# A change to a kernel

A Trainium2 kernel in Tile for eight cores. Each change is traced through the code before it is run; then its result is given, and at the end why.

## The inputs

From the reference program:

~~~python
kernel_name = 'mk_decoder_postln_d1_seqx_r8_aa621c'
~~~

The reference program's inputs, by name, type and shape, before any split over the cores:

~~~text
x: bfloat16 [64, 64, 256]
ctx_1024: bfloat16 [64, 64, 128]
fside_BxSx2_0: bfloat16 [64, 64, 2]
L0_attn_Wq: bfloat16 [256, 256]
L0_attn_bq: bfloat16 [256]
L0_attn_Wk: bfloat16 [256, 256]
L0_attn_bk: bfloat16 [256]
L0_attn_Wv: bfloat16 [256, 256]
L0_attn_bv: bfloat16 [256]
L0_attn_Wo: bfloat16 [256, 256]
L0_attn_bo: bfloat16 [256]
L0_xattn_Wq: bfloat16 [256, 256]
L0_xattn_Wkv: bfloat16 [128, 512]
L0_xattn_Wout: bfloat16 [256, 256]
L0_xattn_bout: bfloat16 [256]
L0_ffn_w_gate: bfloat16 [1024, 256]
L0_ffn_w_up: bfloat16 [1024, 256]
L0_ffn_w_down: bfloat16 [256, 1024]
~~~

## The kernel

This version passes the check below. Parts that the changes do not touch are left out, as marked.

~~~python
import math
import ml_dtypes
import numpy as np
from concourse import mybir
from concourse.kernels.custom_comms.operand import get_peer_info
from concourse.libnrt import PhysicalAddress, logical_to_physical_core_id
BF = mybir.dt.bfloat16
F32 = mybir.dt.float32
ACT = mybir.ActivationFunctionType
ALU = mybir.AluOpType
SH = ("core_a", "core_b", "hbm")
def input_shard_spec():
# ... lines 13 to 17 left out
def _const_tables():
    p = np.arange(128)
    ident = np.eye(128, dtype=np.float32)
    start = 2 ** (-(2 ** (-(math.log2(16) - 3))))
# ... lines 22 to 24 left out
    bias = np.zeros((128, 8, 64), np.float32)
    for pair in range(8):
        for par in range(2):
            rows = slice(64 * par, 64 * par + 64)
            kk = k[rows][:, None]
            bias[rows, pair, :] = np.where(kk <= q[None, :], -4 * slopes[2 * pair + par] * (q[None, :] - kk), -1e5)
    mask = np.zeros((128, 8), np.float32)
    for par in range(2):
        mask[:, par] = (p // 16) % 2 == par
    for c in range(4):
        mask[:, 2 + c] = (p // 8) % 4 == c
    ones_s = np.zeros((128, 32), np.float32)
    ones_s[:64, :16] = 1
    ones_s[64:, 16:] = 1
    ones_x = np.zeros((128, 2, 32), np.float32)
    for ab in range(2):
        ones_x[:64, ab, 16 * ab : 16 * ab + 8] = 1
        ones_x[64:, ab, 16 * ab + 8 : 16 * ab + 16] = 1
    avg = np.full((128, 128), 1.0 / 256, np.float32)
    cm = np.zeros((128, 2, 256), np.float32)
    for ft in range(2):
        cm[:, ft, :] = -1.0 / 256
        cm[p, ft, ft * 128 + p] += 1.0
    sel = np.zeros((128, 2, 128), np.float32)
    for a in range(2):
        for h in range(2):
            for t in range(2):
                cols = np.arange(128) % 8 == a * 4 + h * 2 + t
                sel[a * 2 + h, 0, cols] = 1.0
                sel[4 + a * 2 + h, 1, cols] = -1.0 if t == 0 else 1.0
    one = np.concatenate([ident, mask, bias.reshape(128, 512)], axis=1).astype(ml_dtypes.bfloat16)
    two = np.concatenate(
        [ones_s, ones_x.reshape(128, 64), avg, cm.reshape(128, 512), sel.reshape(128, 256)], axis=1
    ).astype(ml_dtypes.bfloat16)
    small = np.zeros((128, 8), np.float32)
    small[:, 0:6] = mask[:, 0:6]
    small[:, 6] = 1e-5
    return one, two, small
def kernel(tc, ins, outs):
# ... lines 64 to 72 left out
    halves = range(2)
    with tc.sbuf_pool(name="sb", bufs=1) as sb, tc.sbuf_pool(name="wk", bufs=2) as wk, tc.psum_pool(
        name="ps", bufs=1
    ) as ps:
        def unit(name):
            return ps.tile([128, 2, 512], F32, name=name, tag="u", bufs=4)
        xT = sb.tile([128, 2, 512], BF, name="xT")
        wqT = sb.tile([128, 2, 256], BF, name="wqT")
        wkT = sb.tile([128, 2, 256], BF, name="wkT")
        wvT = sb.tile([128, 2, 256], BF, name="wvT")
        cT = sb.tile([128, 1, 512], BF, name="cT")
        wxoT = sb.tile([128, 2, 256], BF, name="wxoT")
        wgT = sb.tile([128, 2, 1024], BF, name="wgT")
        wuT = sb.tile([128, 2, 1024], BF, name="wuT")
        wdT = sb.tile([128, 8, 256], BF, name="wdT")
        one = sb.tile([128, 648], BF, name="one")
        two = sb.tile([128, 992], BF, name="two")
        small = sb.tile([128, 8], F32, name="small")
        pos = sb.tile([128, 4, 2], BF, name="pos")
        wo = sb.tile([128, 2, 256], BF, name="wo")
        wxq = sb.tile([128, 2, 256], BF, name="wxq")
        wkv = sb.tile([128, 1, 512], BF, name="wkv")
        bcol = sb.tile([128, 4, 2], BF, name="bcol")
        nc.scalar.dma_start(out=pos[:], in_=f2d.rearrange("(i p) a -> p i a", p=128))
        nc.scalar.dma_start(out=small[:], in_=small_d[:, :])
        nc.scalar.dma_start(out=bcol[:, 0, :], in_=ins["L0_attn_bq"].rearrange("(t p) -> p t", p=128))
        nc.scalar.dma_start(out=one[:], in_=one_d[:, :])
        nc.sync.dma_start_transpose(xT[:], x2d)
        nc.sync.dma_start_transpose(wqT[:], ins["L0_attn_Wq"][:, :])
        nc.sync.dma_start_transpose(wkT[:], ins["L0_attn_Wk"][:, :])
        nc.sync.dma_start_transpose(wvT[:], ins["L0_attn_Wv"][:, :])
        nc.sync.dma_start(out=two[:], in_=two_d[:, :])
        nc.sync.dma_start(out=wkv[:, 0, :], in_=ins["L0_xattn_Wkv"][:, :])
        nc.sync.dma_start_transpose(cT[:], c2d)
        nc.sync.dma_start(out=wo[:], in_=ins["L0_attn_Wo"].rearrange("(t p) o -> p t o", p=128))
        nc.sync.dma_start(out=wxq[:], in_=ins["L0_xattn_Wq"].rearrange("(t p) o -> p t o", p=128))
        nc.sync.dma_start_transpose(wxoT[:], ins["L0_xattn_Wout"][:, :])
        nc.sync.dma_start_transpose(wgT[:], ins["L0_ffn_w_gate"][:, :])
        nc.sync.dma_start_transpose(wuT[:], ins["L0_ffn_w_up"][:, :])
        nc.sync.dma_start_transpose(wdT[:], ins["L0_ffn_w_down"][:, :])
        for i, nm in enumerate(["L0_attn_bv", "L0_attn_bo", "L0_xattn_bout"]):
            nc.gpsimd.dma_start(out=bcol[:, 1 + i, :], in_=ins[nm].rearrange("(t p) -> p t", p=128))
        ident = one[:, 0:128]
        bmask = one[:, 128:136]
        abias = one[:, 136:648].rearrange("p (t r q) -> p t r q", t=2, r=4)
        ones_s = two[:, 0:32]
        ones_x = two[:, 32:96].rearrange("p (a c) -> p a c", a=2)
        avg = two[:, 96:224]
        cm = two[:, 224:736].rearrange("p (t o) -> p t o", t=2)
        sel = two[:, 736:992].rearrange("p (c o) -> p c o", c=2)
        eps = small[:, 6:7]
        warm = sb.tile([128, 512], BF, name="warm")
        nc.vector.memset(warm[:], 0.0)
        vbd = [sb.tile([128, 4, 8, 32], BF, name=f"vbd{h}") for h in halves]
        vx = [sb.tile([128, 4, 768], BF, name=f"vx{h}") for h in halves]
        brow = sb.tile([128, 2, 256], BF, name="brow")
        onesr = sb.tile([128, 256], BF, name="onesr")
        mhalf = sb.tile([128, 2], F32, name="mhalf")
        nc.vector.memset(vbd[0][:], 0.0)
        nc.vector.memset(vbd[1][:], 0.0)
        nc.vector.memset(brow[:], 0.0)
        nc.gpsimd.memset(onesr[:], 1.0)
        nc.gpsimd.memset(mhalf[:], -0.5)
        for h in halves:
            nc.gpsimd.memset(vx[h][:], 0.0)
        pw = unit("pw")
        for i in range(11):
            nc.tensor.matmul(pw[:, i % 2, :], warm[:, 0:128], warm[:], start=True, stop=True)
        ang = sb.tile([128, 4, 2, 4], F32, name="ang")
        an1 = sb.tile([128, 32], F32, name="an1")
        trg = sb.tile([128, 4, 8], BF, name="trg")
        a3 = ang[:, :, 1, :].rearrange("p i (a h) -> p i a h", a=2)
        nc.vector.tensor_copy(a3[:, :, :, 0], pos[:])
        nc.vector.tensor_scalar(a3[:, :, :, 1], pos[:], 0.01, None, op0=ALU.mult)
        nc.vector.tensor_scalar(ang[:, :, 0, :], ang[:, :, 1, :], math.pi / 2, None, op0=ALU.add)
        angf = ang[:].rearrange("p i c a -> p (i c a)")
        MAGIC = 12582912.0
        nc.vector.tensor_scalar(an1[:], angf, 1.0 / (2 * math.pi), MAGIC, op0=ALU.mult, op1=ALU.add)
        nc.vector.tensor_scalar(an1[:], an1[:], MAGIC, -2 * math.pi, op0=ALU.subtract, op1=ALU.mult)
        nc.vector.tensor_tensor(angf, angf, an1[:], op=ALU.add)
        nc.vector.tensor_scalar(angf, angf, math.pi, -math.pi, op0=ALU.min, op1=ALU.max)
        nc.scalar.activation(trg[:].rearrange("p i c -> p (i c)"), angf, ACT.Sin)
        tc.keep_in_program_order(nc.scalar.preload_act_table_set("natural_log_exp_and_others"))
        qT = [sb.tile([128, 2, 256], BF, name=f"qT{h}") for h in halves]
        kbd = [sb.tile([128, 2, 4, 2, 64], BF, name=f"kbd{h}") for h in halves]
        kxbd = [sb.tile([128, 2, 4, 4, 64], BF, name=f"kxbd{h}") for h in halves]
        qr = [sb.tile([128, 2, 256], BF, name=f"qr{h}") for h in halves]
        x1T = [sb.tile([128, 2, 256], BF, name=f"x1T{h}") for h in halves]
        x2T = [sb.tile([128, 2, 256], BF, name=f"x2T{h}") for h in halves]
        cs = sb.tile([128, 2, 512], BF, name="cs")
# ... lines 163 to 252 stand in the diff
            a = w2.rearrange("p t (f c) -> p t f c", c=2)
            b = w.rearrange("p t (f c) -> p t f c", c=2)
            nc.gpsimd.tensor_copy(a[:, :, :, 0], b[:, :, :, 1])
# ... lines 256 to 541 stand in the diff
            for h in range(2):
                tl = slice(2 * h, 2 * h + 2)
                for arm in tc.SwitchCoreId([mybir.EngineType.Pool, mybir.EngineType.SP], n=256):
                    rank = arm.logical % 8
                    base = arm.logical - rank
                    root = PhysicalAddress.from_phys(logical_to_physical_core_id(base, arm.node_id_4), node_id=arm.node_id_4)
                    if rank:
                        pa = PhysicalAddress.from_phys(int(arm) % 128, node_id=arm.node_id_4)
                        peer = get_peer_info(pa, root)
                        cc.remote_dma(
                            every[:, rank, tl, :],
                            mine[:, tl, :],
                            remote_sem=cc.sems[h],
                            pid=peer.peer_pid,
                            routing_id=peer.peer_routing_id,
                            dma_engine_mask=peer.peer_dma_mask,
                        )
                    else:
                        if h == 0:
                            cc.wait_entry_barrier(synchronizes=[every[:]])
                        total = 0
                        for r in range(1, 8):
                            pa = PhysicalAddress.from_phys(
                                logical_to_physical_core_id(base + r, arm.node_id_4), node_id=arm.node_id_4
                            )
                            total += bin(get_peer_info(pa, root).peer_dma_mask).count("1")
                        cc.wait_inc(cc.sems[h], total, acquire=[every[:, 1:8, tl, :]])
                        nc.sync.dma_start(out=out_v[:, 0, tl, :], in_=mine[:, tl, :])
                        for i in (2 * h, 2 * h + 1):
                            nc.sync.dma_start(out=out_v[:, 1:8, i, :], in_=every[:, 1:8, i, :])
~~~

## The check

Each version is built for the chip and then run in the instruction-level simulator with its race detector on. The run must end, and the outputs must be finite and agree with the reference within bounds. A version can fail by a data race, a semaphore race, a deadlock, NaN or inf, wrong values, a read of memory that it has not written, or a refusal by the build. The simulator fills memory that was never written with NaN and refuses most reads of bytes that still belong to an earlier tile. Tile gives a tile its slot at its first write; tiles of one tag take their slots in the order in which the code first writes them, while other ready work may be reordered; a deadlock over slots is found when the kernel is built.

## Change 1, to the kernel above

~~~diff
--- before.py
+++ after.py
@@ -163,90 +163,8 @@
         woc = sb.tile([128, 2, 256], BF, name="woc")
         wxoc = sb.tile([128, 2, 256], BF, name="wxoc")
         mine = sb.tile([128, 4, 256], BF, name="mine")
-        def proj_qk(h):
-            pq = unit("pq")
-            pk = unit("pk")
-            for w, pp in ((wqT, pq), (wkT, pk)):
-                for ft in range(2):
-                    for kt in range(2):
-                        nc.tensor.matmul(
-                            pp[:, ft, 0:256],
-                            w[:, kt, 128 * ft : 128 * ft + 128],
-                            xT[:, kt, 256 * h : 256 * h + 256],
-                            start=kt == 0,
-                            stop=kt == 1,
-                        )
-            for ft in range(2):
-                nc.vector.tensor_scalar(qT[h][:, ft, :], pq[:, ft, 0:256], bcol[:, 0, ft : ft + 1], None, op0=ALU.add)
-            kc = wk.tile([128, 2, 256], BF, name="kc")
-            nc.scalar.activation(kc[:], pk[:, :, 0:256], ACT.Copy)
-            for par in range(2):
-                nc.vector.tensor_scalar(
-                    kbd[h][:, :, :, par, :],
-                    kc[:].rearrange("p t (b s) -> p t b s", b=4),
-                    small[:, par : par + 1],
-                    None,
-                    op0=ALU.mult,
-                )
-        def proj_v(h):
-            pv = unit("pv")
-            for b in range(4):
-                t0 = 256 * h + 64 * b
-                for kt in range(2):
-                    for par in range(2):
-                        nc.tensor.matmul(
-                            pv[64 * par : 64 * par + 64, 0, 128 * b : 128 * b + 128],
-                            xT[:, kt, t0 : t0 + 64],
-                            wvT[:, kt, :].rearrange("p (r z c) -> p r z c", z=2, c=16)[:, :, par, :],
-                            start=kt == 0,
-                            stop=kt == 1,
-                        )
-            for par in range(2):
-                nc.vector.tensor_copy(
-                    vbd[h][64 * par : 64 * par + 64, :, :, 16 * par : 16 * par + 16],
-                    pv[64 * par : 64 * par + 64, 0, :].rearrange("p (b r c) -> p b r c", b=4, c=16),
-                )
-        def prep_wo():
-            pw = unit("pwo")
-            for it in range(2):
-                for ot in range(2):
-                    nc.tensor.matmul(
-                        pw[:, 0, 256 * it : 256 * it + 256],
-                        wo[:, ot, 128 * it : 128 * it + 128],
-                        cm[:, ot, :],
-                        start=ot == 0,
-                        stop=ot == 1,
-                    )
-            nc.vector.tensor_copy(woc[:].rearrange("p t o -> p (t o)"), pw[:, 0, :])
-            for kt in range(2):
-                nc.tensor.matmul(pw[0:1, 1, 0:256], bcol[:, 1, kt : kt + 1], woc[:, kt, :], start=kt == 0, stop=False)
-            for kt in range(2):
-                nc.tensor.matmul(pw[0:1, 1, 0:256], bcol[:, 2, kt : kt + 1], cm[:, kt, :], start=False, stop=kt == 1)
-            for kt in range(2):
-                nc.tensor.matmul(pw[0:1, 1, 256:512], bcol[:, 3, kt : kt + 1], cm[:, kt, :], start=kt == 0, stop=kt == 1)
-            nc.vector.tensor_copy(brow[0:1, :, :].rearrange("p t o -> p (t o)"), pw[0:1, 1, :])
-        def prep_wxo():
-            pw = unit("pwx")
-            for it in range(2):
-                for ot in range(2):
-                    nc.tensor.matmul(
-                        pw[:, 0, 256 * it : 256 * it + 256],
-                        wxoT[:, ot, 128 * it : 128 * it + 128],
-                        cm[:, ot, :],
-                        start=ot == 0,
-                        stop=ot == 1,
-                    )
-            nc.vector.tensor_copy(wxoc[:].rearrange("p t o -> p (t o)"), pw[:, 0, :])
-        def prep_cs():
-            trT = sb.tile([8, 512], BF, name="trT")
-            pt = unit("ptr")
-            for i in range(4):
-                nc.tensor.matmul(pt[0:8, 0, 128 * i : 128 * i + 128], trg[:, i, :], ident, start=True, stop=True)
-            nc.vector.tensor_copy(trT[:], pt[0:8, 0, :])
-            pc = unit("pc")
-            for c in range(2):
-                nc.tensor.matmul(pc[:, c, :], sel[0:8, c, :], trT[:], start=True, stop=True)
-            nc.scalar.activation(cs[:], pc[:], ACT.Copy)
+        gt = [sb.tile([128, 8, 256], BF, name=f"gt{h}") for h in halves]
+        trT = sb.tile([8, 512], BF, name="trT")
         wk2 = sb.tile([128, 1, 256], BF, name="wk2")
         wxq2 = sb.tile([128, 2, 256], BF, name="wxq2")
         def swap_pairs(w2, w):
@@ -256,286 +174,399 @@
             nc.gpsimd.tensor_copy(a[:, :, :, 1], b[:, :, :, 0])
         swap_pairs(wk2[:], wkv[:, :, 0:256])
         swap_pairs(wxq2[:], wxq[:])
-        def rope(dst, pq, h, eng):
-            t1 = wk.tile([128, 2, 256], BF, name="t1")
-            t2 = wk.tile([128, 2, 256], BF, name="t2")
-            for t, c in ((t1, 0), (t2, 1)):
-                nc.vector.tensor_tensor(
-                    t[:],
-                    pq[:, c, :].rearrange("p (t s) -> p t s", t=2),
-                    cs[:, c, 256 * h : 256 * h + 256].unsqueeze(1).broadcast_to([128, 2, 256]),
-                    op=ALU.mult,
-                )
-            eng.tensor_tensor(dst[:], t1[:], t2[:], op=ALU.add)
-        def cross_k(h):
-            pp = unit("pkx")
-            for c, w in ((0, wkv), (1, wk2)):
+        ops = {}
+        R = {}
+        def op(eng, name, *deps):
+            def add(fn):
+                ops[name] = (eng, deps, fn)
+                return fn
+            return add
+        def mm(out, lhsT, rhs, first, last):
+            nc.tensor.matmul(out, lhsT, rhs, start=first, stop=last, skip_group_check=True)
+        def two_col(ap):
+            return ap.rearrange("p (t s) -> p t s", t=2)
+        @op("P", "tr")
+        def _():
+            pt = R["tr"] = unit("ptr")
+            for i in range(4):
+                mm(pt[0:8, 0, 128 * i : 128 * i + 128], trg[:, i, :], ident, True, True)
+        @op("A", "trT", "tr")
+        def _():
+            nc.scalar.activation(trT[:], R["tr"][0:8, 0, :], ACT.Copy)
+        @op("P", "pc", "trT")
+        def _():
+            pc = R["pc"] = unit("pc")
+            for c in range(2):
+                mm(pc[:, c, :], sel[0:8, c, :], trT[:], True, True)
+        @op("A", "cs", "pc")
+        def _():
+            nc.scalar.activation(cs[:], R["pc"][:], ACT.Copy)
+        def centred(name, w, wc):
+            @op("P", name)
+            def _():
+                pw = R[name] = unit("pw" + name)
+                for it in range(2):
+                    for ot in range(2):
+                        mm(pw[:, 0, 256 * it : 256 * it + 256], w[:, ot, 128 * it : 128 * it + 128], cm[:, ot, :], ot == 0, ot == 1)
+            @op("V", name + "c", name)
+            def _():
+                nc.vector.tensor_copy(wc[:].rearrange("p t o -> p (t o)"), R[name][:, 0, :])
+        centred("wo", wo, woc)
+        centred("wx", wxoT, wxoc)
+        @op("P", "br", "woc")
+        def _():
+            pb = R["br"] = unit("pbr")
+            for kt in range(2):
+                mm(pb[0:1, 0, 0:256], bcol[:, 1, kt : kt + 1], woc[:, kt, :], kt == 0, False)
+            for kt in range(2):
+                mm(pb[0:1, 0, 0:256], bcol[:, 2, kt : kt + 1], cm[:, kt, :], False, kt == 1)
+            for kt in range(2):
+                mm(pb[0:1, 0, 256:512], bcol[:, 3, kt : kt + 1], cm[:, kt, :], kt == 0, kt == 1)
+        @op("V", "brc", "br")
+        def _():
+            nc.vector.tensor_copy(brow[0:1, :, :].rearrange("p t o -> p (t o)"), R["br"][0:1, 0, :])
+        def half_ops(h):
+            H = "AB"[h]
+            tok = slice(256 * h, 256 * h + 256)
+            def hop(eng, name, *deps):
+                return op(eng, H + name, *[d[1:] if d[0] == "*" else H + d for d in deps])
+            r = {}
+            for nm, w in (("q", wqT), ("k", wkT)):
+                @hop("P", nm)
+                def _(nm=nm, w=w):
+                    pp = r[nm] = unit("p" + nm)
+                    for ft in range(2):
+                        for kt in range(2):
+                            mm(pp[:, ft, 0:256], w[:, kt, 128 * ft : 128 * ft + 128], xT[:, kt, tok], kt == 0, kt == 1)
+            @hop("V", "qe", "q")
+            def _():
                 for ft in range(2):
-                    nc.tensor.matmul(
-                        pp[:, c, 256 * ft : 256 * ft + 256],
-                        w[:, 0, 128 * ft : 128 * ft + 128],
-                        cT[:, 0, 256 * h : 256 * h + 256],
-                        start=True,
-                        stop=True,
-                    )
-            kr = wk.tile([128, 2, 256], BF, name="kr")
-            rope(kr, pp, h, nc.gpsimd)
-            for c in range(4):
-                nc.gpsimd.tensor_scalar(
-                    kxbd[h][:, :, :, c, :],
-                    kr[:].rearrange("p t (b s) -> p t b s", b=4),
-                    small[:, 2 + c : 3 + c],
-                    None,
-                    op0=ALU.mult,
-                )
-        def cross_v(h):
-            pv = unit("pvx")
-            for b in range(4):
-                t0 = 256 * h + 64 * b
+                    nc.vector.tensor_scalar(qT[h][:, ft, :], r["q"][:, ft, 0:256], bcol[:, 0, ft : ft + 1], None, op0=ALU.add)
+            @hop("A", "kc", "k")
+            def _():
+                kc = r["kc"] = wk.tile([128, 2, 256], BF, name="kc")
+                nc.scalar.activation(kc[:], r["k"][:, :, 0:256], ACT.Copy)
+            @hop("V", "kb", "kc")
+            def _():
                 for par in range(2):
-                    nc.tensor.matmul(
-                        pv[64 * par : 64 * par + 64, 0, 128 * b : 128 * b + 128],
-                        cT[:, 0, t0 : t0 + 64],
-                        wkv[:, 0, 256:512].rearrange("p (r z c) -> p r z c", z=2, c=8)[:, :, par, :],
-                        start=True,
-                        stop=True,
-                    )
-            for par in range(2):
-                nc.vector.tensor_copy(
-                    vx[h][64 * par : 64 * par + 64, :, :].rearrange("p b (q c) -> p b q c", c=48)[:, :, :, 8 * par : 8 * par + 8],
-                    pv[64 * par : 64 * par + 64, 0, :].rearrange("p (b q c) -> p b q c", b=4, c=8),
-                )
-        def normalize(pol):
-            ln = wk.tile([128, 512], F32, name="ln")
-            nc.scalar.activation(ln[:], pol[:, 1, :], ACT.Ln)
-            r = wk.tile([128, 512], F32, name="r")
-            nc.scalar.activation(r[:], ln[:], ACT.Exp, scale=-1.0)
-            at = wk.tile([128, 2, 256], BF, name="at")
-            nc.vector.tensor_tensor(at[:].rearrange("p t s -> p (t s)"), pol[:, 0, :], r[:], op=ALU.mult)
-            return at
-        def lnorm(pz, dst):
-            sq = wk.tile([128, 512], BF, name="sq")
-            nc.scalar.activation(sq[:], pz[:, 0, :], ACT.Square)
-            yield
-            for ft in range(2):
-                nc.tensor.matmul(pz[:, 1, 0:256], avg, sq[:, 256 * ft : 256 * ft + 256], start=ft == 0, stop=ft == 1)
-            lv = wk.tile([128, 256], F32, name="lv")
-            nc.scalar.activation(lv[:], pz[:, 1, 0:256], ACT.Ln, bias=eps)
-            rs = wk.tile([128, 256], F32, name="rs")
-            nc.scalar.activation(rs[:], lv[:], ACT.Exp, scale=-0.5)
-            nc.vector.tensor_tensor(
-                dst[:],
-                pz[:, 0, :].rearrange("p (t s) -> p t s", t=2),
-                rs[:].unsqueeze(1).broadcast_to([128, 2, 256]),
-                op=ALU.mult,
-            )
-            yield
-        def self_scores(h, pts):
+                    nc.vector.tensor_scalar(
+                        kbd[h][:, :, :, par, :],
+                        r["kc"][:].rearrange("p t (b s) -> p t b s", b=4),
+                        small[:, par : par + 1],
+                        None,
+                        op0=ALU.mult,
+                    )
+            @hop("P", "v")
+            def _():
+                pv = r["v"] = unit("pv")
+                for b in range(4):
+                    t0 = 256 * h + 64 * b
+                    for kt in range(2):
+                        for par in range(2):
+                            mm(
+                                pv[64 * par : 64 * par + 64, 0, 128 * b : 128 * b + 128],
+                                xT[:, kt, t0 : t0 + 64],
+                                wvT[:, kt, :].rearrange("p (r z c) -> p r z c", z=2, c=16)[:, :, par, :],
+                                kt == 0,
+                                kt == 1,
+                            )
+            @hop("V", "ve", "v")
+            def _():
+                for par in range(2):
+                    nc.vector.tensor_copy(
+                        vbd[h][64 * par : 64 * par + 64, :, :, 16 * par : 16 * par + 16],
+                        r["v"][64 * par : 64 * par + 64, 0, :].rearrange("p (b r c) -> p b r c", b=4, c=16),
+                    )
             for rp in range(2):
-                s = unit("s")
-                for r in range(2):
-                    rg = 2 * rp + r
-                    nc.tensor.matmul(
-                        s[:, r, :].rearrange("p (t b q) -> p t b q", t=2, b=4),
-                        ident,
-                        abias[:, :, rg, :].unsqueeze(2).broadcast_to([128, 2, 4, 64]),
-                        start=True,
-                        stop=False,
-                        skip_group_check=True,
-                    )
+                @hop("P", f"s{rp}", "qe", "kb")
+                def _(rp=rp):
+                    s = r["s", rp] = unit("s")
+                    for g in range(2):
+                        mm(
+                            s[:, g, :].rearrange("p (t b q) -> p t b q", t=2, b=4),
+                            ident,
+                            abias[:, :, 2 * rp + g, :].unsqueeze(2).broadcast_to([128, 2, 4, 64]),
+                            True,
+                            False,
+                        )
+                    for ft in range(2):
+                        for b in range(4):
+                            for g in range(2):
+                                rows = slice(32 * (2 * rp + g), 32 * (2 * rp + g) + 32)
+                                mm(
+                                    s[:, g, 256 * ft + 64 * b : 256 * ft + 64 * b + 64],
+                                    kbd[h][rows, ft, b, :, :],
+                                    qT[h][rows, ft, 64 * b : 64 * b + 64],
+                                    False,
+                                    True,
+                                )
+                @hop("A", f"e{rp}", f"s{rp}")
+                def _(rp=rp):
+                    pt = r["pt", rp] = wk.tile([128, 2, 512], BF, name="pt", bufs=8)
+                    nc.scalar.activation(pt[:], r["s", rp][:], ACT.Exp, scale=0.25)
+            @hop("P", "o", "ve", "e0", "e1")
+            def _():
+                pol = r["pol"] = unit("pol")
+                for rg in range(4):
+                    mm(pol[32 * rg : 32 * rg + 32, 1, :], ones_s, r["pt", rg // 2][:, rg % 2, :], True, True)
                 for ft in range(2):
                     for b in range(4):
-                        for r in range(2):
-                            rg = 2 * rp + r
-                            rows = slice(32 * rg, 32 * rg + 32)
-                            nc.tensor.matmul(
-                                s[:, r, 256 * ft + 64 * b : 256 * ft + 64 * b + 64],
-                                kbd[h][rows, ft, b, :, :],
-                                qT[h][rows, ft, 64 * b : 64 * b + 64],
-                                start=False,
-                                stop=True,
-                                skip_group_check=True,
+                        for rg in range(4):
+                            mm(
+                                pol[32 * rg : 32 * rg + 32, 0, 256 * ft + 64 * b : 256 * ft + 64 * b + 64],
+                                vbd[h][:, b, 4 * ft + rg, :],
+                                r["pt", rg // 2][:, rg % 2, 256 * ft + 64 * b : 256 * ft + 64 * b + 64],
+                                True,
+                                True,
                             )
-                pt = wk.tile([128, 2, 512], BF, name="pt", bufs=8)
-                nc.scalar.activation(pt[:], s[:], ACT.Exp, scale=0.25)
-                pts.append(pt)
-                yield
-        def self_out(h, pts):
-            pol = unit("pol")
             for ft in range(2):
+                @hop("P", f"O{ft}", "ve", f"x{2 * ft}e", f"x{2 * ft + 1}e", "vxe")
+                def _(ft=ft):
+                    if ft == 0:
+                        r["POL"] = unit("pol")
+                    pol = r["POL"]
+                    for z in range(2):
+                        for rg in range(4):
+                            mm(
+                                pol[32 * rg : 32 * rg + 32, 1, 256 * ft : 256 * ft + 256],
+                                ones_x[:, z, :],
+                                r["PT", ft, rg // 2][:, rg % 2, 256 * z : 256 * z + 256],
+                                z == 0,
+                                z == 1,
+                            )
+                    for b in range(4):
+                        for z in range(2):
+                            for rg in range(4):
+                                w0 = (4 * ft + rg) * 96 + 32 * z
+                                mm(
+                                    pol[32 * rg : 32 * rg + 32, 0, 256 * ft + 64 * b : 256 * ft + 64 * b + 64],
+                                    vx[h][:, b, w0 : w0 + 32],
+                                    r["PT", ft, rg // 2][:, rg % 2, 256 * z + 64 * b : 256 * z + 64 * b + 64],
+                                    z == 0,
+                                    z == 1,
+                                )
+            for up in range(2):
+                c = (lambda t: t.upper()) if up else (lambda t: t)
+                pk = "POL" if up else "pol"
+                dst = (x2T if up else x1T)[h]
+                @hop("A", c("ln"), "O1" if up else "o")
+                def _(pk=pk, up=up):
+                    ln = r["ln", up] = wk.tile([128, 512], F32, name="ln")
+                    nc.scalar.activation(ln[:], r[pk][:, 1, :], ACT.Ln)
+                @hop("A", c("r"), c("ln"))
+                def _(up=up):
+                    rr = r["r", up] = wk.tile([128, 512], F32, name="r")
+                    nc.scalar.activation(rr[:], r["ln", up][:], ACT.Exp, scale=-1.0)
+                @hop("V", c("at"), c("r"))
+                def _(up=up, pk=pk):
+                    at = r["at", up] = wk.tile([128, 2, 256], BF, name="at")
+                    nc.vector.tensor_tensor(
+                        at[:].rearrange("p t s -> p (t s)"), r[pk][:, 0, :], r["r", up][:], op=ALU.mult
+                    )
+                @hop("P", c("wp"), "*brc", *(["n1"] if up else []))
+                def _(up=up):
+                    pz = r["pz", up] = unit("pz")
+                    for o in range(2):
+                        z = pz[:, 0, 256 * o : 256 * o + 256]
+                        mm(z, brow[:, up, 128 * o : 128 * o + 128], onesr[:], o == 0, False)
+                        if up:
+                            mm(z, ident, x1T[h][:, o, :], False, False)
+                        else:
+                            for kt in range(2):
+                                mm(z, cm[:, kt, 128 * o : 128 * o + 128], xT[:, kt, tok], False, False)
+                @hop("P", c("w"), c("wp"), c("at"), "*wxc" if up else "*woc")
+                def _(up=up):
+                    for o in range(2):
+                        z = r["pz", up][:, 0, 256 * o : 256 * o + 256]
+                        for kt in range(2):
+                            mm(z, (wxoc if up else woc)[:, kt, 128 * o : 128 * o + 128], r["at", up][:, kt, :], False, kt == 1)
+                @hop("A", c("sq"), c("w"))
+                def _(up=up):
+                    sq = r["sq", up] = wk.tile([128, 512], BF, name="sq")
+                    nc.scalar.activation(sq[:], r["pz", up][:, 0, :], ACT.Square)
+                @hop("P", c("av"), c("sq"))
+                def _(up=up):
+                    for ft in range(2):
+                        mm(r["pz", up][:, 1, 0:256], avg, r["sq", up][:, 256 * ft : 256 * ft + 256], ft == 0, ft == 1)
+                @hop("A", c("lv"), c("av"))
+                def _(up=up):
+                    lv = wk.tile([128, 256], F32, name="lv")
+                    nc.scalar.activation(lv[:], r["pz", up][:, 1, 0:256], ACT.Ln, bias=eps)
+                    rs = r["rs", up] = wk.tile([128, 256], F32, name="rs")
+                    nc.scalar.activation(rs[:], lv[:], ACT.Exp, scale=-0.5)
+                @hop("V", "n2" if up else "n1", c("lv"))
+                def _(up=up, dst=dst):
+                    nc.vector.tensor_tensor(
+                        dst[:],
+                        two_col(r["pz", up][:, 0, :]),
+                        r["rs", up][:].unsqueeze(1).broadcast_to([128, 2, 256]),
+                        op=ALU.mult,
+                    )
+            @hop("P", "Q", "n1")
+            def _():
+                pq = r["Q"] = unit("pqx")
+                for c, w in ((0, wxq), (1, wxq2)):
+                    for o in range(2):
+                        for kt in range(2):
+                            mm(pq[:, c, 256 * o : 256 * o + 256], w[:, kt, 128 * o : 128 * o + 128], x1T[h][:, kt, :], kt == 0, kt == 1)
+            @hop("P", "K")
+            def _():
+                pp = r["K"] = unit("pkx")
+                for c, w in ((0, wkv), (1, wk2)):
+                    for ft in range(2):
+                        mm(pp[:, c, 256 * ft : 256 * ft + 256], w[:, 0, 128 * ft : 128 * ft + 128], cT[:, 0, tok], True, True)
+            def rope(dst, pq):
+                t1 = wk.tile([128, 2, 256], BF, name="t1")
+                t2 = wk.tile([128, 2, 256], BF, name="t2")
+                for t, c in ((t1, 0), (t2, 1)):
+                    nc.vector.tensor_tensor(
+                        t[:], two_col(pq[:, c, :]), cs[:, c, tok].unsqueeze(1).broadcast_to([128, 2, 256]), op=ALU.mult
+                    )
+                nc.vector.tensor_tensor(dst[:], t1[:], t2[:], op=ALU.add)
+            @hop("V", "Qr", "Q", "*cs")
+            def _():
+                rope(qr[h], r["Q"])
+            @hop("V", "Kr", "K", "*cs")
+            def _():
+                kr = r["kr"] = wk.tile([128, 2, 256], BF, name="kr")
+                rope(kr, r["K"])
+            @hop("V", "Kb", "Kr")
+            def _():
+                for c in range(4):
+                    nc.vector.tensor_scalar(
+                        kxbd[h][:, :, :, c, :],
+                        r["kr"][:].rearrange("p t (b s) -> p t b s", b=4),
+                        small[:, 2 + c : 3 + c],
+                        None,
+                        op0=ALU.mult,
+                    )
+            @hop("P", "vx")
+            def _():
+                pv = r["vx"] = unit("pvx")
                 for b in range(4):
-                    for rg in range(4):
-                        nc.tensor.matmul(
-                            pol[32 * rg : 32 * rg + 32, 0, 256 * ft + 64 * b : 256 * ft + 64 * b + 64],
-                            vbd[h][:, b, 4 * ft + rg, :],
-                            pts[rg // 2][:, rg % 2, 256 * ft + 64 * b : 256 * ft + 64 * b + 64],
-                            start=True,
-                            stop=True,
+                    t0 = 256 * h + 64 * b
+                    for par in range(2):
+                        mm(
+                            pv[64 * par : 64 * par + 64, 0, 128 * b : 128 * b + 128],
+                            cT[:, 0, t0 : t0 + 64],
+                            wkv[:, 0, 256:512].rearrange("p (r z c) -> p r z c", z=2, c=8)[:, :, par, :],
+                            True,
+                            True,
                         )
-            for rg in range(4):
-                nc.tensor.matmul(pol[32 * rg : 32 * rg + 32, 1, :], ones_s, pts[rg // 2][:, rg % 2, :], start=True, stop=True)
-            at = normalize(pol)
-            yield
-            pz = unit("pz")
-            for o in range(2):
-                z = pz[:, 0, 256 * o : 256 * o + 256]
-                nc.tensor.matmul(z, brow[:, 0, 128 * o : 128 * o + 128], onesr[:], start=True, stop=False)
-                for kt in range(2):
-                    nc.tensor.matmul(z, cm[:, kt, 128 * o : 128 * o + 128], xT[:, kt, 256 * h : 256 * h + 256], start=False, stop=False)
-                for kt in range(2):
-                    nc.tensor.matmul(z, woc[:, kt, 128 * o : 128 * o + 128], at[:, kt, :], start=False, stop=kt == 1)
-            yield from lnorm(pz, x1T[h])
-        def cross_q(h):
-            pq = unit("pqx")
-            for c, w in ((0, wxq), (1, wxq2)):
-                for o in range(2):
-                    for kt in range(2):
-                        nc.tensor.matmul(
-                            pq[:, c, 256 * o : 256 * o + 256],
-                            w[:, kt, 128 * o : 128 * o + 128],
-                            x1T[h][:, kt, :],
-                            start=kt == 0,
-                            stop=kt == 1,
-                        )
-            rope(qr[h], pq, h, nc.vector)
-            yield
-        def cross_scores(h, pts):
-            for ft in range(2):
-                for rp in range(2):
-                    s = unit("s")
-                    for ab in range(2):
+            @hop("V", "vxe", "vx")
+            def _():
+                for par in range(2):
+                    nc.vector.tensor_copy(
+                        vx[h][64 * par : 64 * par + 64, :, :].rearrange("p b (q c) -> p b q c", c=48)[
+                            :, :, :, 8 * par : 8 * par + 8
+                        ],
+                        r["vx"][64 * par : 64 * par + 64, 0, :].rearrange("p (b q c) -> p b q c", b=4, c=8),
+                    )
+            for n in range(4):
+                ft, rp = divmod(n, 2)
+                @hop("P", f"x{n}", "Qr", "Kb")
+                def _(ft=ft, rp=rp):
+                    s = r["S", ft, rp] = unit("s")
+                    for z in range(2):
                         for b in range(4):
-                            for r in range(2):
-                                rg = 2 * rp + r
-                                rows = slice(32 * rg, 32 * rg + 32)
-                                nc.tensor.matmul(
-                                    s[:, r, 256 * ab + 64 * b : 256 * ab + 64 * b + 64],
-                                    kxbd[h][rows, ft, b, 2 * ab : 2 * ab + 2, :],
+                            for g in range(2):
+                                rows = slice(32 * (2 * rp + g), 32 * (2 * rp + g) + 32)
+                                mm(
+                                    s[:, g, 256 * z + 64 * b : 256 * z + 64 * b + 64],
+                                    kxbd[h][rows, ft, b, 2 * z : 2 * z + 2, :],
                                     qr[h][rows, ft, 64 * b : 64 * b + 64],
-                                    start=True,
-                                    stop=True,
+                                    True,
+                                    True,
                                 )
-                    pt = wk.tile([128, 2, 512], BF, name="pt", bufs=8)
-                    nc.scalar.activation(pt[:], s[:], ACT.Exp, scale=1.0 / math.sqrt(8.0))
-                    pts[ft, rp] = pt
-                    yield
-        def cross_out(h, pts):
-            pol = unit("pol")
-            for ft in range(2):
-                for b in range(4):
-                    for ab in range(2):
-                        for rg in range(4):
-                            w0 = (4 * ft + rg) * 96 + 32 * ab
-                            nc.tensor.matmul(
-                                pol[32 * rg : 32 * rg + 32, 0, 256 * ft + 64 * b : 256 * ft + 64 * b + 64],
-                                vx[h][:, b, w0 : w0 + 32],
-                                pts[ft, rg // 2][:, rg % 2, 256 * ab + 64 * b : 256 * ab + 64 * b + 64],
-                                start=ab == 0,
-                                stop=ab == 1,
-                            )
-                for ab in range(2):
-                    for rg in range(4):
-                        nc.tensor.matmul(
-                            pol[32 * rg : 32 * rg + 32, 1, 256 * ft : 256 * ft + 256],
-                            ones_x[:, ab, :],
-                            pts[ft, rg // 2][:, rg % 2, 256 * ab : 256 * ab + 256],
-                            start=ab == 0,
-                            stop=ab == 1,
-                        )
-            at = normalize(pol)
-            yield
-            pz = unit("pz")
-            for o in range(2):
-                z = pz[:, 0, 256 * o : 256 * o + 256]
-                nc.tensor.matmul(z, brow[:, 1, 128 * o : 128 * o + 128], onesr[:], start=True, stop=False)
-                nc.tensor.matmul(z, ident, x1T[h][:, o, :], start=False, stop=False)
-                for kt in range(2):
-                    nc.tensor.matmul(z, wxoc[:, kt, 128 * o : 128 * o + 128], at[:, kt, :], start=False, stop=kt == 1)
-            yield from lnorm(pz, x2T[h])
-        def ffn(h):
-            gt = wk.tile([128, 8, 256], BF, name="gt")
-            for c4 in range(2):
-                pg = unit("pg")
-                pu = unit("pu")
-                for w, pp in ((wgT, pg), (wuT, pu)):
-                    ppr = pp[:].rearrange("p a (c s) -> p (a c) s", c=2)
-                    for c in range(4):
-                        hc = 4 * c4 + c
-                        for kt in range(2):
-                            nc.tensor.matmul(
-                                ppr[:, c, :], w[:, kt, 128 * hc : 128 * hc + 128], x2T[h][:, kt, :], start=kt == 0, stop=kt == 1
-                            )
-                sg = wk.tile([128, 1024], BF, name="sg")
-                yield
-                nc.scalar.activation(sg[:], pg[:].rearrange("p a s -> p (a s)"), ACT.Silu)
-                nc.vector.tensor_tensor(
-                    gt[:, 4 * c4 : 4 * c4 + 4, :].rearrange("p c s -> p (c s)"), sg[:], pu[:].rearrange("p a s -> p (a s)"), op=ALU.mult
-                )
-                yield
-            py = unit("py")
-            st = wk.tile([128, 2, 6], F32, name="st")
-            mv = wk.tile([128, 2, 2], F32, name="mv")
-            ve = wk.tile([128, 2], F32, name="ve")
-            rs3 = wk.tile([128, 2], F32, name="rs3")
+                @hop("A", f"x{n}e", f"x{n}")
+                def _(ft=ft, rp=rp):
+                    pt = r["PT", ft, rp] = wk.tile([128, 2, 512], BF, name="pt", bufs=8)
+                    nc.scalar.activation(pt[:], r["S", ft, rp][:], ACT.Exp, scale=1.0 / math.sqrt(8.0))
+            for c2 in range(4):
+                @hop("P", f"g{c2}", "n2")
+                def _(c2=c2):
+                    pgu = r["g", c2] = unit("pgu")
+                    for k, w in enumerate((wgT, wuT)):
+                        for c in range(2):
+                            hc = 2 * c2 + c
+                            for kt in range(2):
+                                mm(
+                                    pgu[:, k, 256 * c : 256 * c + 256],
+                                    w[:, kt, 128 * hc : 128 * hc + 128],
+                                    x2T[h][:, kt, :],
+                                    kt == 0,
+                                    kt == 1,
+                                )
+                @hop("A", f"m{c2}", f"g{c2}")
+                def _(c2=c2):
+                    sg = r["sg", c2] = wk.tile([128, 512], BF, name="sg", bufs=4)
+                    nc.scalar.activation(sg[:], r["g", c2][:, 0, :], ACT.Silu)
+                @hop("V", f"u{c2}", f"m{c2}")
+                def _(c2=c2):
+                    nc.vector.tensor_tensor(
+                        gt[h][:, 2 * c2 : 2 * c2 + 2, :].rearrange("p c s -> p (c s)"),
+                        r["sg", c2][:],
+                        r["g", c2][:, 1, :],
+                        op=ALU.mult,
+                    )
             for i in range(2):
-                y = py[:, i, 0:256]
                 ts = slice(128 * i, 128 * i + 128)
-                for hc in range(8):
-                    nc.tensor.matmul(y, gt[:, hc, ts], wdT[:, hc, :], start=hc == 0, stop=hc == 7, skip_group_check=True)
-                    if hc == 0:
-                        for ft in range(2):
-                            nc.tensor.matmul(
-                                y[:, 128 * ft : 128 * ft + 128],
-                                x2T[h][:, ft, ts],
-                                ident,
-                                start=False,
-                                stop=False,
-                                skip_group_check=True,
-                            )
-                nc.vector.bn_stats(st[:, i, :], y)
-                nc.vector.bn_aggr(mv[:, i, :], st[:, i, :])
-                nc.vector.tensor_scalar(ve[:, i : i + 1], mv[:, i, 1:2], 1e-5, None, op0=ALU.add)
-                nc.gpsimd.tensor_tensor(rs3[:, i : i + 1], ve[:, i : i + 1], mhalf[:, i : i + 1], op=ALU.pow)
-                nc.vector.tensor_scalar(
-                    mine[:, 2 * h + i, :], y, mv[:, i, 0:1], rs3[:, i : i + 1], op0=ALU.subtract, op1=ALU.mult
-                )
-                yield
-        def chain(h):
-            proj_qk(h)
-            yield
-            pts = []
-            yield from self_scores(h, pts)
-            yield from self_out(h, pts)
-            yield from cross_q(h)
-            ptx = {}
-            yield from cross_scores(h, ptx)
-            yield from cross_out(h, ptx)
-            yield from ffn(h)
-        ab = [chain(0), chain(1)]
-        extra = {
-            "v0": lambda: proj_v(0),
-            "v1": lambda: proj_v(1),
-            "wo": prep_wo,
-            "wx": prep_wxo,
-            "cs": prep_cs,
-            "k0": lambda: cross_k(0),
-            "k1": lambda: cross_k(1),
-            "c0": lambda: cross_v(0),
-            "c1": lambda: cross_v(1),
+                @hop("P", f"d{i}", "u0", "u1", "u2", "u3")
+                def _(i=i, ts=ts):
+                    if "y" not in r:
+                        r["y"] = unit("py")
+                    y = r["y"][:, i, 0:256]
+                    for hc in range(8):
+                        mm(y, gt[h][:, hc, ts], wdT[:, hc, :], hc == 0, hc == 7)
+                        if hc == 0:
+                            for ft in range(2):
+                                mm(y[:, 128 * ft : 128 * ft + 128], x2T[h][:, ft, ts], ident, False, False)
+                @hop("V", f"st{i}", f"d{i}")
+                def _(i=i):
+                    st = wk.tile([128, 6], F32, name="st")
+                    mv = r["mv", i] = wk.tile([128, 2], F32, name="mv", bufs=4)
+                    ve = wk.tile([128, 1], F32, name="ve")
+                    rs3 = r["rs3", i] = wk.tile([128, 1], F32, name="rs3", bufs=4)
+                    nc.vector.bn_stats(st[:], r["y"][:, i, 0:256])
+                    nc.vector.bn_aggr(mv[:], st[:])
+                    nc.vector.tensor_scalar(ve[:], mv[:, 1:2], 1e-5, None, op0=ALU.add)
+                    nc.gpsimd.tensor_tensor(rs3[:], ve[:], mhalf[:, 0:1], op=ALU.pow)
+                @hop("V", f"y{i}", f"st{i}")
+                def _(i=i):
+                    nc.vector.tensor_scalar(
+                        mine[:, 2 * h + i, :],
+                        r["y"][:, i, 0:256],
+                        r["mv", i][:, 0:1],
+                        r["rs3", i][:],
+                        op0=ALU.subtract,
+                        op1=ALU.mult,
+                    )
+        for h in halves:
+            half_ops(h)
+        order = {
+            "P": "Aq Bq Ak Bk tr Av As0 As1 Bv wo pc Ao br AK Bs1 Awp Aw Bs0 BK Bwp Aav Bo wx AQ Bw Bav Ax3 Ax2 BQ "
+            "Ax1 Avx Ax0 Bvx Bx0 Bx1 AO0 Bx2 Bx3 AO1 BO0 BO1 AWP AW BWP AAV BW BAV Ag1 Ag2 Ag0 Ag3 Bg0 Bg2 Bg1 "
+            "Bg3 Ad0 Ad1 Bd0 Bd1",
+            "A": "Akc Bkc trT Ae0 Ae1 cs Aln Ar Be1 Asq Be0 Alv Bln Br Bsq Blv Ax3e Ax2e Ax1e Ax0e Bx0e Bx1e Bx2e "
+            "Bx3e ALN AR BLN BR ASQ ALV BSQ BLV Am1 Am0 Am2 Am3 Bm0 Bm2 Bm1 Bm3",
+            "V": "Aqe Akb Bqe Ave Bkb woc Bve brc Aat AKr AKb BKr An1 Bat AQr wxc Bn1 BKb BQr Avxe Bvxe AAT BAT An2 "
+            "Bn2 Au1 Au0 Au2 Au3 Bu2 Bu0 Bu1 Bu3 Ast0 Ast1 Ay0 Ay1 Bst0 Bst1 By0 By1",
         }
-        order = (
-            "A A A v0 B wo B A B v1 cs A B A k0 B A B c0 A A B k1 A A B wx c1 "
-            "A B A B A B B A B B A B A A A A A A B B B B B B"
-        )
+        todo = {e: o.split() for e, o in order.items()}
+        assert sorted(sum(todo.values(), [])) == sorted(ops), set(ops) ^ set(sum(todo.values(), []))
+        done = set()
         with tc.manual_schedule(engines={mybir.EngineType.PE, mybir.EngineType.Activation, mybir.EngineType.DVE}):
-            for step in order.split():
-                if step in extra:
-                    extra[step]()
-                else:
-                    next(ab["AB".index(step)], None)
-            for g in ab:
-                for _ in g:
-                    pass
+            while any(todo.values()):
+                n0 = len(done)
+                for e in "PAV":
+                    while todo[e]:
+                        eng, deps, fn = ops[todo[e][0]]
+                        assert eng == e
+                        if not all(d in done for d in deps):
+                            break
+                        fn()
+                        done.add(todo[e].pop(0))
+                assert len(done) > n0, {e: t[:1] for e, t in todo.items()}
         every = sb.tile([128, 8, 4, 256], BF, name="every")
         out_v = out.rearrange("b s e -> (b s) e").rearrange("(r i p) e -> p r i e", r=8, p=128)
         with tc.collective(replica_groups=[list(range(8))], shared_outs=[every[:]], sems=2) as cc:
~~~

### Trace

1. Hunks, in order.
   - The eager helpers (`proj_qk`, `proj_v`, `prep_*`) go. `gt` moves from pool `wk` to two `sb` tiles, and `trT` moves to the top level.
   - New `ops`, `R`, `op`, `mm`, and global ops tr, trT, pc, cs, wo, woc, wx, wxc, br, brc. PSUM tag `u` (4 slots of 2 banks) and `brow` are touched.
   - `half_ops(h)` re-creates both chains as named ops. Tags touched: kc, pt (8), ln, r, at, sq, lv, rs, t1, t2, kr, sg (4), st, ve, mv (4), rs3 (4).
   - Gate and up now share one unit per two chunks.
   - `order` and the emission loop replace `chain`. The collective and its semaphores are unchanged.

2. Does `assert sorted(...) == sorted(ops)` hold? Each half defines 25 P ops: q k v s0 s1 o O0 O1 wp w av WP W AV Q K vx x0-x3 g0-g3 d0 d1. The string holds 25 for A and 25 for B, plus tr, wo, pc, br, wx. In "A", each half has kc e0 e1 ln r sq lv, four x·e, LN R SQ LV, m0-m3, plus trT and cs. In "V", each half has qe kb ve at Kr Kb n1 Qr vxe AT n2 u0-u3 st0 st1 y0 y1, plus woc, wxc, brc. The joined string literals all end in a space. Names differ by case (`Aw`/`AW`, `Ak`/`AK`), so none collides.

3. Late binding: do the deferred functions see the right loop values? `_(nm=nm, w=w)`, `_(rp=rp)`, `_(ft=ft, rp=rp)`, `_(c2=c2)`, `_(i=i, ts=ts)`, `_(pk=pk, up=up)` and `_(up=up, dst=dst)` freeze them. `h`, `tok` and `r` belong to one call of `half_ops`. The lambda `c` is used only while decorating; inner loops over `c` are local. Nothing is left to a late value.

4. Emission. Round one: P emits Aq Bq Ak Bk tr Av and stops at As0, which needs Aqe. A emits Akc Bkc trT. V emits Aqe Akb Bqe Ave Bkb and stops at woc. Round two: P runs As0 As1 Bv wo pc and stops at Ao; A emits Ae0 Ae1 cs; V emits woc Bve. Round three starts with Ao br AK Bs1. Every read of `r[...]` follows its producer by a dependency or by a longer chain, for example Aat through r, ln, o. No early lookup occurs.

5. Can the four `u` slots lock up, since PE runs ahead of its evacuations? Warm-up `pw` has no reader beyond PE. Aq, Bq, Ak take the other three slots and Bk takes `pw`'s. tr then needs a release: Akc and Aqe need only Ak and Aq, both earlier on PE, so they proceed. Akb, Bqe and Bkc follow likewise.
   - Av, As0, As1, Bv, wo: Ave frees v; Ae0 and Ae1 wait only for earlier trT. Bve stands behind woc, which needs wo; live there is {Bv, wo} plus draining units.
   - Ao, br, AK, Bs1: the set is exactly four. brc frees br, Aln/Ar/Aat free Ao, AKr frees AK (cs is before Aln on A). None needs a later PE op.

6. The middle stretch is tighter. Awp holds pzA from its start to An1. Bs0, BK and Bwp bring the set to {pzA, Bs0, BK, pzB}. Bo needs a fifth: Asq needs Aw, already issued, then Be0 frees Bs0; BKr frees BK. wx makes {pzA, pzB, polB, wx}. AQ depends on An1, which needs Alv, Aav and Be0, all earlier, so pzA is gone. wxc stands behind AQr on V; does AQ need wx's slot? No: pzA's is free, and Bat also frees polB after Bln and Br. Bw and Bav add no unit. This closes on the early position of Aav and Bo.

7. Cross and tail. Ax3, Ax2: Bsq and Blv precede Ax3e on A and need Bw and Bav, already issued; Bn1 then frees pzB. Avxe follows BQr, which needs BQ, earlier on P. From AO0 the long holds are POL A and POL B; Bx2, Bx3 use the other two slots and their exponentials come before ALN. AWP then BWP: PZ A plus PZ B plus POL B, with POL A released by AAT. ASQ waits behind BLN and BR, whose BO1 is already past. Ag1 Ag2 Ag0 Ag3 need PZ B gone: Bn2 needs BLV and BAV, both earlier. Bg0 needs Au1, which needs Am1, first in order. The last two units are the two `py`. No cycle is present.

8. The `wk` tags. pt: order Ae0 Ae1 Be1 Be0 Ax3e Ax2e Ax1e Ax0e fills eight; Bx0e and Bx1e reuse slots freed by Ao, Bx2e and Bx3e those freed by Bo. at, r, sq, rs: a third tile needs the first half's Aw, Aat, Aav, An1, all earlier. kr and kc have two tiles for two slots. ve's third write, in Bst0, needs the GpSimd power of Ast0, which needs only Ast0's `ve`. mv and rs3 have four tiles for four slots.

9. Split LN accumulation: `mm(z, brow..., onesr[:], o == 0, False)` starts column group 256:512 without a start. Is stale data added? The Trainium skill's PSUM page says the first flag clears the bits of the whole 2 KiB bank over the written quadrants. The o=0 matmul writes 128 partitions, so o=1 finds its bits clear and overwrites. Starting o=1 would have wiped o=0's bits before `w` accumulates into both; that is avoided. `av` starts in the other bank.
   In O, z=0 starts and z=1 accumulates per quadrant, with only other quadrants between. In br, the second group starts after the first is complete. In s, each g has its own bank.

10. Bank conflicts. Ast0 reads bank 0 of `py` while Ad1 writes bank 1. Silu reads bank 0 of `pgu` and the multiply bank 1. ln reads bank 1 of pol, at bank 0. The same page forbids two engines on one bank and quadrant; these pairs differ in bank. Row tiles in s and x go to separate banks per g, and PSUM operands of VectorE stay at one per instruction.

11. Legality and space. GpSimd gets only SBUF `ve`, `mhalf`, `rs3`. K's rope add and kxbd masks move to VectorE with SBUF operands. `r["sg"]` is [128,512], matching `gt` 2×256 and bank 1. Space: gt stays 2×4096 B, sg stays 4096 B in total, and the st and mv changes are a few bytes. `brow[0:1]` takes 512 columns from `R["br"][0:1, 0, :]`, same layout as before: 0:256 for `up`=0, 256:512 for 1.

12. Values. Exp scales, masks, biases, residuals (xT through cm, x1T through ident) and LN2's variance term are retained. x PT keys (ft, rp) match `r["PT", ft, rg // 2]`. `mine[:, 2*h+i]` is written before the collective is emitted.

13. Weighing: the riskiest access is the unstarted o=1 group in wp, closed by `o == 0` clearing the whole bank; next is the `u` slot order, closed by step 6. No fault survives; a pass is forecast, with the remaining doubt on the builder's handling of slots.

Verdict before the run: it passes the check (chance of passing: 86 in 100).

### Result

The version passed the check.

## Why change 1 passed

A near version deadlocked:

~~~text
concourse.bass_interp.DeadlockException: Deadlock detected!
Tile pz_523 (needed by I-524, InstMatmult from kernel.py::185) is waiting for a slot of tag 'u' of pool 'ps' (bufs=4); all of that tag's slots are held by pkx_504, pvx_450, pvx_509, pwwx_518.
If the tiles on a line above must be live at the same time, raise bufs= for their tag or give some of them another tag.
Core 0, ins I-525, InstMatmult from kernel.py::185 deadlocked waiting for instruction I-524, InstMatmult from kernel.py::185 to start in instruction I-525
Core 0, ins I-526, InstMatmult from kernel.py::185 deadlocked waiting for instruction I-525, InstMatmult from kernel.py::185 to start in instruction I-526
[cut]
~~~

From that version to this one:

~~~diff
--- before.py
+++ after.py
@@ -512,7 +512,7 @@
             for i in range(2):
                 ts = slice(128 * i, 128 * i + 128)
-                @hop("P", f"d{i}", "u3")
+                @hop("P", f"d{i}", "u0", "u1", "u2", "u3")
                 def _(i=i, ts=ts):
-                    if i == 0:
+                    if "y" not in r:
                         r["y"] = unit("py")
                     y = r["y"][:, i, 0:256]
@@ -545,12 +545,11 @@
             half_ops(h)
         order = {
-            "P": "Aq Ak tr Av As0 As1 pc Bq Bk wo Ao Bs0 br Bs1 AK Awp Bv Aw Avx Aav Bo BK Bvx wx Bwp AQ Bw Bav "
-            "Ax0 Ax1 Ax2 Ax3 BQ AO0 AWP Bx0 AO1 Bx1 AW Bx2 AAV Bx3 BO0 Ag0 BO1 BWP Ag1 BW BAV "
-            "Ag2 Ag3 Bg0 Bg1 Ad0 Ad1 Bg2 Bg3 Bd0 Bd1",
-            "A": "Akc trT Ae0 Ae1 Bkc Aln Ar cs Be0 Asq Be1 Alv Bln Br Bsq Blv "
-            "Ax0e Ax1e Ax2e Ax3e Bx0e ALN AR Bx1e ASQ Bx2e ALV Bx3e BLN BR BSQ BLV "
-            "Am0 Am1 Am2 Am3 Bm0 Bm1 Bm2 Bm3",
-            "V": "Aqe Akb Ave Bqe Bkb woc brc Aat AKr AKb Bve An1 Bat AQr Avxe Bn1 BKr BKb wxc BQr Bvxe "
-            "AAT An2 BAT Bn2 Au0 Au1 Au2 Au3 Bu0 Ast0 Bu1 Ast1 Ay0 Ay1 Bu2 Bu3 Bst0 Bst1 By0 By1",
+            "P": "Aq Bq Ak Bk tr Av As0 As1 Bv wo pc Ao br AK Bs1 Awp Aw Bs0 BK Bwp Aav Bo wx AQ Bw Bav Ax3 Ax2 BQ "
+            "Ax1 Avx Ax0 Bvx Bx0 Bx1 AO0 Bx2 Bx3 AO1 BO0 BO1 AWP AW BWP AAV BW BAV Ag1 Ag2 Ag0 Ag3 Bg0 Bg2 Bg1 "
+            "Bg3 Ad0 Ad1 Bd0 Bd1",
+            "A": "Akc Bkc trT Ae0 Ae1 cs Aln Ar Be1 Asq Be0 Alv Bln Br Bsq Blv Ax3e Ax2e Ax1e Ax0e Bx0e Bx1e Bx2e "
+            "Bx3e ALN AR BLN BR ASQ ALV BSQ BLV Am1 Am0 Am2 Am3 Bm0 Bm2 Bm1 Bm3",
+            "V": "Aqe Akb Bqe Ave Bkb woc Bve brc Aat AKr AKb BKr An1 Bat AQr wxc Bn1 BKb BQr Avxe Bvxe AAT BAT An2 "
+            "Bn2 Au1 Au0 Au2 Au3 Bu2 Bu0 Bu1 Bu3 Ast0 Ast1 Ay0 Ay1 Bst0 Bst1 By0 By1",
         }
         todo = {e: o.split() for e, o in order.items()}
~~~

The riskiest place is PE's early order under the four-slot tag `u`. PE claims units in program order, while their release waits on VectorE or ScalarE, whose orders are also fixed.

In the near version PE ran `Avx Aav Bo BK Bvx wx Bwp AQ`, and VectorE ran `An1 Bat AQr Avxe Bn1 BKr BKb wxc BQr Bvxe`. The message lists as holders `pkx_504`, `pvx_450`, `pvx_509` and `pwwx_518`. By their names and allocation order these are BK, Avx, Bvx and wx, with `pz_523` belonging to Bwp. All four evacuations stand behind AQr, which needs AQ, and AQ stands behind Bwp on PE. That closes the cycle.

The passing orders break it: `Awp Aw Bs0 BK Bwp Aav Bo wx AQ` on PE and `AKr AKb BKr An1 Bat AQr wxc` on VectorE. BKr comes before AQr, and Avx and Bvx are claimed only after BQ. At AQ only wx and half B's pz still wait behind AQr, for wxc and Bn1: An1 has freed half A's pz, while BKr and Be0 have freed BK and Bs0. The deciding rule, that a claim must not wait on a release queued behind a consumer of a later claim, follows from the code's orders and the message's slot list.

On a chip. No chip run of this version is shown, and a pass in the simulator leaves that open.

The trace in hindsight. The forecast was right. Step 6 decided it: it asked whether AQ needs wx's slot while wxc stands behind AQr, and answered from An1 and Bat.

Step 2 is false at "Each half defines 25 P ops" and "The string holds 25 for A and 25 for B": its own list and the string give 27 per half. It is also false at "The joined string literals all end in a space": the last literal of each string does not, which is harmless. Step 4 overstates at "Every read of `r[...]` follows its producer by a dependency or by a longer chain": O1 reads `r["POL"]`, which O0 sets, and O1 does not depend on O0, so only the place of O0 before O1 in the PE list keeps that lookup safe.

Step 13 ranked the unstarted `o` = 1 group above the slot order; the near run failed on the slot order. The result settles the doubt over the builder's handling of slots.

To carry over. When a manual schedule reorders PE work over a pool tag with few slots, list the live tiles at each claim and check that some holder's release does not sit, on its own engine, behind an op that needs a later PE claim.
